# A change to a kernel

A Trainium2 kernel in raw Bass. Each change is traced through the code before it is run; then its result is given, and at the end why.

## The inputs

The reference program's inputs, by name, type and shape:

~~~text
L0_attn_x: float32 [1, 4096, 512]
L0_attn_w_qkv: float32 [1536, 512]
L0_attn_w_out: float32 [512, 512]
L0_attn_w_c1: float32 [128, 512]
L0_attn_w_c2: float32 [1, 128]
L0_ffn_w_gate: int8 [512, 2048]
L0_ffn_w_up: int8 [512, 2048]
L0_ffn_w_down: int8 [2048, 512]
L0_ffn_s_gate: float32 [2048]
L0_ffn_s_up: float32 [2048]
L0_ffn_s_down: float32 [512]
~~~

## The kernel

This version passes the check below. Parts that the changes do not touch are left out, as marked.

~~~python
from contextlib import ExitStack
import concourse.bass as bass
from concourse import mybir
F32 = mybir.dt.float32
F16 = mybir.dt.float16
BF16 = mybir.dt.bfloat16
I32 = mybir.dt.int32
ALU = mybir.AluOpType
ACT = mybir.ActivationFunctionType
AX = mybir.AxisListType
P = 128
EMB = 512
# ... lines 13 to 22 left out
NB = TILE // P
# ... lines 24 to 41 left out
def build(nc, x, xT, w_qkvT, w_outT, w_gate, w_up, w_down, s_gate, s_up, s_down, rope, mask_mid, mask_first, unit,
# ... lines 43 to 48 left out
    with ctx:
# ... lines 50 to 395 left out
        def _(sp):
# ... lines 397 to 500 left out
            def body(t, attn, ffn, more, first_x1=False):
                a, f = t, t - 1
                if attn:
# ... lines 504 to 519 left out
                    if more:
# ... lines 521 to 540 left out
        def _(pool):
# ... lines 542 to 641 left out
            def reload_columns(a):
                wait(proj_done, pool, a, NB - 1)
                pool.sem_inc(passed, 1)
                for src, dst, columns in ((w_gate, wg, slice(0, 2 * SWAPPED)), (w_up, wu, slice(0, SWAPPED))):
                    done(columns_in, pool.dma_start(dst[:, :, columns],
                                                    src.rearrange("(k p) n -> p k n", p=P)[:, :, columns]), 16)
            def split_low(a, j, ffn, parts=range(4)):
                for i in parts:
                    wait(qk_high, pool, a, 4 * j + i)
                    last = pool.tensor_tensor(*low_operands(j, i, ffn), ALU.subtract)
                    if i == 1 and not ffn:
                        last.then_inc(first_q_low, 1)
                if parts[-1] == 3:
                    done(qk_low, last, 1 if ffn or j > 2 else 3)
            def rope_sums(a, j, ffn):
                place = rope_place(j, ffn)
                wait(rope_read, pool, a, j)
                pool.tensor_tensor(place[0], place[0], place[1], ALU.subtract)
                done(rope_done, pool.tensor_tensor(place[2], place[2], place[3], ALU.add))
            def invert_deviation1(a, j):
                i = j % 2
                wait(ln1_chain, pool, a, 3 * j + 2)
                done(rstd1, pool.tensor_tensor(rstd[:, i:i + 1], mean_var[:, i, 1:2], half_power[:, :], ALU.pow))
            def first():
                a, ffn = 0, False
                rope_sums(a, 2, ffn)
                for s in range(STEPS):
                    split_probs(a, s, ffn)
                    if s == 0:
                        split_low(a, 2, ffn)
                    if s == 2:
                        rope_sums(a, 3, ffn)
                    if s in (3, 4):
                        split_low(a, 3, ffn, range(2 * (s - 3), 2 * (s - 2)))
                    if s in (9, 10, 12):
                        sum_w({9: 0, 10: 1, 12: 2}[s])
                invert_deviation1(a, 0)
                sum_second_x()
                invert_deviation1(a, 1)
                for i in range(FIRST_TURNED):
                    pool.wait_ge(first_probsT_in[i], 16 * STEPS // FIRST_TURNED)
                wait(pv_done, pool, a, STEPS - 5)
                for src, dst in ((w_gate, wg), (w_up, wu)):
                    pool.dma_start(dst[:, :, :], src.rearrange("(k p) n -> p k n", p=P)).then_inc(wffn_in, 16)
                sum_w(3)
                split_low(a + 1, 0, True, range(2))
                invert_deviation1(a, 2)
                split_low(a + 1, 0, True, range(2, 4))
                for j in range(2):
                    keep_x1(a, j, ffn)
                invert_deviation1(a, 3)
                for j in range(2, NB):
                    keep_x1(a, j, ffn)
            def body(t, attn, ffn, more, loads=False):
                a, f = t, t - 1
                if attn:
                    for j in range(1, NB):
                        split_low(a, j, ffn)
                for s in range(STEPS):
                    if attn and s:
                        split_probs(a, s - 1, ffn)
                    if s:
                        split_fuse(f, s - 1)
                    if attn and 5 <= s < 9:
                        add_out_weights(a, f, s - 5)
                    if attn and 11 <= s < 15:
                        add_front_o(a, f, s - 11)
                    if loads and s == 10:
                        lessen_v_weights()
                    if loads and s in (6, 8, 10, 12):
                        if s == 6:
                            wait(qk_low, pool, 0, NB - 1)
                            pool.sem_inc(passed, 1)
                            wait(pv_done, pool, 0, STEPS - 1)
                        part = slice((s // 2 - 3) * STEPS // 4, (s // 2 - 2) * STEPS // 4)
                        pool.dma_start(wd[:, part, :], w_down.rearrange("(s p) n -> p s n", p=P)[:, part, :])\
                            .then_inc(wd_in, 16)
                if attn:
                    split_probs(a, STEPS - 1, ffn)
                split_fuse(f, STEPS - 1)
# ... lines 722 to 728 stand in the diff
                for j in range(NB):
                    i = 2 + j % 2
                    wait(ln2_chain, pool, f, 4 * j + 3)
                    done(rstd2, pool.tensor_tensor(rstd[:, i:i + 1], mean_var[:, i, 1:2], half_power[:, :], ALU.pow))
                    if attn and j >= 2:
                        for kept in range(2 * j - 4, 2 * j - 2):
                            keep_x1(a, kept, ffn)
# ... lines 736 to 741 stand in the diff
            with pool.Fori(2, NT - 1) as t:
                body(t, True, True, True)
            body(NT - 1, True, True, False)
            body(NT, False, True, False)
        @block.tensor
        def _(pe):
            def product(dst, pairs, onto=False):
                for i, (lhsT, rhs) in enumerate(pairs):
                    last = pe.matmul(dst, lhsT, rhs, start=(i == 0 and not onto), stop=(i == len(pairs) - 1),
                                     skip_group_check=onto)
                return last
            def quarter(dst, lhsT, rhs, onto=False):
                return product(dst, [(lhsT[:, k, :], rhs[:, k, :]) for k in range(KC // 2)], onto)
            def qkv(j, part, dst, parts=range(KC)):
                cols = slice(part * EMB, (part + 1) * EMB)
                for k in parts:
                    last = pe.matmul(dst, xT_sb[:, j, k, :], wqkv[:, k, cols], start=(k == 0), stop=(k == KC - 1))
                return last
            def project_even(a, j, ffn, early=False, parts=range(KC)):
                wait_xT(pe, a, j)
                if parts[0]:
                    pass
                elif early:
                    wait(*((v_low, pe, a - 1, 2) if j == 0 else (proj_read, pe, a - 1, 0)))
                elif ffn:
                    wait(*((proj_read, pe, a - 1, 2 * j + 1) if j < 2 else (rope_read, pe, a, j - 2)))
                elif j == NB - 1:
                    wait(rope_read, pe, a, 0)
                even, _ = qk_banks(j, ffn)
                for k in parts:
                    pe.matmul(even, xT_sb[:, j, k, :], wqkv[:, k, 0:EMB], start=(k == 0), stop=(k == KC - 1))
            def project_odd(a, j, ffn, early=False, parts=range(KC)):
                if parts[0] == 0 and early:
                    wait(*((v_low, pe, a - 1, 2) if j == 0 else (v_low, pe, a - 1, 3)))
                if j == 0 and not ffn:
                    for k in parts:
                        pe.wait_ge(wq_odd_in[k], 16)
                        last = pe.matmul(qk_banks(j, ffn)[1], xT_sb[:, j, k, :], wqkv[:, k, EMB:2 * EMB], start=(k == 0),
                                         stop=(k == KC - 1))
                else:
                    last = qkv(j, 1, qk_banks(j, ffn)[1], parts)
                if parts[-1] == KC - 1:
                    done(qk_done, last)
            def pair_first(a, i):
                front_low, front_high, back_low, back_high = x_quarters(i)
                low_even, odd_less_even, high_even, high_odd = w_quarters()
                done(first_product, quarter(pair_banks(i)[2], front_low, low_even))
            def pair_second(a, i):
                front_low, front_high, back_low, back_high = x_quarters(i)
                low_even, odd_less_even, high_even, high_odd = w_quarters()
                done(second_product, quarter(pair_banks(i)[0], front_high, high_even))
            def pair_fifth(a, i):
                low_even, odd_less_even, high_even, high_odd = w_quarters()
                pe.wait_ge(w_summed, 4)
                done(fifth_product, quarter(pair_banks(i)[1], x_sums(i)[:, 1, :, :], odd_less_even))
            def pair_sixth(a, i):
                wait(products_kept, pe, a - 2, 4 * i)
                done(sixth_product, quarter(pair_banks(i)[2], x_sums(i)[:, 2, :, :], w_sums[:, 1, :, :], True))
            def pair_seventh(a, i):
                wait(products_kept, pe, a - 2, 4 * i + 2)
                done(seventh_product, quarter(pair_banks(i)[2], x_sums(i)[:, 0, :, :], w_sums[:, 2, :, :], True))
            def pair_third(a, i):
                low_even, odd_less_even, high_even, high_odd = w_quarters()
                wait(products_kept, pe, a - 2, 4 * i + 1)
                done(qk_done, quarter(pair_banks(i)[1], x_sums(i)[:, 3, :, :], high_odd, True))
            def pair_fourth(a, i):
                front_low, front_high, back_low, back_high = x_quarters(i)
                wait(products_kept, pe, a - 2, 4 * i + 3)
                done(qk_done, quarter(pair_banks(i)[2], back_high, w_sums[:, 0, :, :], True))
            def project_pair(a, i):
                for j in (2 * i, 2 * i + 1):
                    wait_xT(pe, a, j)
                wait(*((proj_read, pe, a - 1, NB - 1) if i == 0 else (down_read, pe, a - 2, NB - 1)))
                pair_first(a, i)
                wait(x_summed, pe, a - 1, 7)
                pair_fifth(a, i)
                pair_sixth(a, i)
                pair_second(a, i)
                pair_seventh(a, i)
                pair_third(a, i)
# ... lines 822 to 999 left out
            def spread_maximum(a):
                wait(xmax_found, pe, a - 1, 0)
                wait(proj_read, pe, a, 1)
                done(xmax_spread, pe.matmul(bank32[0][:, 0:P], free_view(next_max[:, :], [[0, P]]), unit_rows[:, :],
                                            start=True, stop=True))
            def down(f, j, attn):
                if j >= 2:
                    wait(down_read, pe, f, j - 2)
                elif attn:
                    wait(*((probs_ready, pe, f + 1, STEPS - 1) if j == 0 else (o_kept, pe, f + 1, STEPS // 2 - 1)))
                else:
                    wait(down_read, pe, f - 1, j + 2)
                if j == 0:
                    pe.wait_ge(wd_in, 4 * 16)
                rows = slice(j * P, (j + 1) * P)
                ending = not attn and j == NB - 1
                for cols in LAST_HALVES if ending else (slice(0, EMB),):
                    dst = bank32[LAST_BANKS[LAST_HALVES.index(cols)] if ending else DOWN_BANKS[j % 2]]
                    for s in range(STEPS):
                        if j == 0 and (s == 0 or s >= STEPS - 2):
                            wait(fuse_low, pe, f, STEPS - 3 if s == 0 else s)
                        for z in range(2):
                            last = pe.matmul(dst[:, cols], fuse[:, s, z, rows], wd[:, s, cols],
                                             start=(s == 0 and z == 0), stop=(s == STEPS - 1 and z == 1))
                    if ending and cols == LAST_HALVES[0]:
                        last.then_inc(last_half_done, 1)
                done(down_done, last)
# ... lines 1027 to 1046 left out
                project_v(a, 0, ffn)
                scores(a, 0, ffn)
                scores(a, 1, ffn)
                project_even(a, 3, ffn)
                for s in range(2, STEPS):
                    scores(a, s, ffn)
                    if s >= 8:
                        weigh_v(a, s - 8, ffn)
                    if s in (2, 3):
                        project_odd(a, 3, ffn, parts=halves[s - 2])
                    if 4 <= s < 10:
                        project_v(a, s // 2 - 1, ffn, halves[s % 2])
                    if s in (10, 11):
                        project_even(a + 1, 0, True, True, halves[s - 10])
                    if s == 12:
                        project_o(a, 0, ffn)
                    if s in (13, 14):
                        project_odd(a + 1, 0, True, True, halves[s - 13])
                    if s == 15:
                        project_even(a + 1, 1, True, True, halves[0])
                for s in range(8, STEPS):
                    weigh_v(a, s, ffn)
                    if s == 8:
                        project_even(a + 1, 1, True, True, halves[1])
                    if s == 9:
                        project_o(a, 1, ffn)
                    if s == 11:
                        project_odd(a + 1, 1, True, True)
                    if s == 13:
                        project_o(a, 2, ffn)
                    if s == 14:
                        project_v(a + 1, 0, True)
                project_early_pair(a + 1)
            def front(t, more, attn=True):
                a, f, ffn = t, t - 1, True
                if attn and is_early(a):
                    project_v(a, 1, ffn)
                    project_v(a, 2, ffn)
                    scores(a, 0, ffn)
                    scores(a, 1, ffn)
                    project_v(a, NB - 1, ffn)
                elif attn:
                    project_values(a)
                for s in range(STEPS):
                    gate_bank, up_bank = bank32[2 * (s % 2)], bank32[2 * (s % 2) + 1]
                    rows = slice(0, TILE)
                    if s == 0 and not attn:
                        wait(columns_in, pe, f - 1, 31)
                        wait(proj_read, pe, f, 1)
                        wait_x1T(pe, f, 0)
                        rows = slice(TILE // 2, TILE)
                        inner(wg, s, gate_bank, slice(0, TILE // 2))
                    if s == 0:
                        pe.wait_ge(wffn_in, 2 * 16)
                        for half in range(2):
                            wait_x1T(pe, f, half)
                    if s == 0:
                        wait(columns_in, pe, f - 1, 31)
                    if s >= 2:
                        wait(gated, pe, f, s - 2)
                    elif attn:
                        wait(*((v_low, pe, a, 2 * s + 1) if is_early(a) else (v_added, pe, a - 2, 2 * s + 1)))
                    elif s == 1:
                        wait(proj_read, pe, f, 3)
                    done(gate_done, inner(wg, s, gate_bank, rows))
                    if s >= 2:
                        wait(fused, pe, f, s - 2)
                    done(up_done, inner(wu, s, up_bank))
                    if attn:
                        if s == 0:
                            scores(a, 2, ffn)
                        if s % 2:
                            for done_s in (s - 3, s - 2):
                                if done_s >= 0:
                                    weigh_v(a, done_s, ffn)
                            for next_s in (s + 2, s + 3):
                                if next_s < STEPS:
                                    scores(a, next_s, ffn)
                if attn:
                    project_o_pair(a, 0)
# ... lines 1127 to 1140 stand in the diff
                    begin_values(a + 1)
            def last_body(t):
                front(t, False, False)
                back(t, False, False)
            halved_bodies(pe, first, front, back, last_body)
        @block.scalar
        def _(act):
            def copy(dst, src, scale=1.0):
                return act.activation(dst, src, ACT.Copy, scale=scale)
            def keep_fuse_high(f, s):
                wait(fused, act, f, s)
                done(fuse_high, copy(fuse[:, s, 0, :], ffn_tmp[:, s % 2, :]))
            def gate_tanh(f, s):
                wait(gate_done, act, f, s)
                if s >= 2:
                    wait(fuse_low, act, f, s - 2)
                done(tanh_done, act.activation(ffn_tmp[:, s % 2, :], bank32[2 * (s % 2)], ACT.Tanh,
                                                scale=tanh_scale[:, s:s + 1]))
            def split_high(a, j, ffn, parts=range(4)):
                wait(rope_done, act, a, j)
                if j >= 2:
                    wait_qkT(act, a, j - 2)
                for i in parts:
                    z, odd = i // 2, i % 2
                    src = free_view(rope_place(j, ffn)[2 * odd], [[HALF, HEADS], [0, 2], [1, HALF]], z * EMB // 2)
                    twice = slice(0, 2) if z == 0 else slice(0, 4, 2)
                    done(qk_high, copy(qk_split[j % 2][:, z, :, twice, odd * HALF:(odd + 1) * HALF], src))
            def keep_v(a, j, ffn):
                if ffn and not is_early(a):
                    if j == 0:
                        wait(pair_summed, act, a - 2, 3 * 1 + 2)
                    wait(proj_done, act, a - 1, j)
                    wait(v_added, act, a - 2, j)
                    done(v_high, copy(v_own[:, j, :, 0, :], v_rows(j).rearrange("p (h d) -> p h d", h=HEADS)))
                    return
                if ffn:
                    wait(proj_done, act, a - 1, j)
                elif j == 0:
                    act.wait_ge(v_setup, V_SETUP_STEPS)
                wait(v_done, act, a, j)
                done(v_high, copy(v_own[:, j, :, 0, :], v_bank(j, ffn).rearrange("p (h d) -> p h d", h=HEADS),
                                  v_scale[:, 1:2]))
            def keep_value_product(a, i, dst, src, n):
                wait(v_product[i], act, a - 2, n)
                done(v_products_kept[i], copy(dst, src, v_scale[:, 1:2]))
            def keep_values_first(a, i):
                keep_value_product(a, i, v_rows(2 * i)[:, 0:HALF_EMB], v_places(i)[3], V_FIRST)
            def keep_values_fifth(a, i):
                keep_value_product(a, i, v_rows(2 * i + 1)[:, HALF_EMB:], v_places(i)[1], V_FIFTH)
            def keep_values_sixth(a, i):
                keep_value_product(a, i, v_rows(2 * i)[:, HALF_EMB:], v_places(i)[3], V_SIXTH)
            def keep_values_seventh(a, i):
                keep_value_product(a, i, v_rows(2 * i + 1)[:, 0:HALF_EMB], v_places(i)[3], V_SEVENTH[i])
            def carry_v(a):
                wait(scale_chain, act, a - 1, 7)
                wait_v_cross(act, a - 1, NB - 1)
                copy(v_cross[0:WINDOW, 0, :, :, :].rearrange("p h z d -> p (h z d)"),
                     v_cross[0:WINDOW, NB, :, :, :].rearrange("p h z d -> p (h z d)"), carry_scale[0:WINDOW, :])
            def keep_first(a, i):
                wait(first_product, act, a - 1, turn_of(i))
                done(products_kept, copy(kept_products(i)[0], pair_banks(i)[2]))
            def keep_early(a):
                wait(first_product, act, a - 1, 0)
                copy(early_products[0], pair_banks(1)[0]).then_inc(early_kept, 1)
            def keep_fifth(a, i):
                wait(fifth_product, act, a - 1, turn_of(i))
                done(products_kept, copy(kept_products(i)[1], pair_banks(i)[1]))
            def keep_sixth(a, i):
                wait(sixth_product, act, a - 1, turn_of(i))
                done(products_kept, copy(kept_products(i)[2], pair_banks(i)[2]))
            def keep_seventh(a, i):
                wait(seventh_product, act, a - 1, turn_of(i))
                done(products_kept, copy(kept_products(i)[3], pair_banks(i)[2]))
            def load_v_weights(a):
                wait(pv_done, act, a, STEPS - 1)
                act.sem_inc(passed, 1)
                act.wait_ge(v_weights_kept, 3 * 16)
                done(v_weights_in, act.dma_start(v_cross[:, 1:NB, :, :, :].rearrange("p b h z d -> p b (h z d)").bitcast(F32),
                                                 kept_v_weights), 16)
            def keep_o_first(a, i):
# ... lines 1221 to 1275 left out
            def front(t, more, attn=True):
# ... lines 1277 to 1322 left out
                if attn:
                    for i in range(2):
                        keep_o_first(a, i)
                    if more and not is_early(a):
# ... lines 1327 to 1336 left out
            def back(t, more, attn=True):
                a, f, ffn = t, t - 1, True
                for j in range(2, NB):
                    if more and j == 2:
                        keep_first(a + 1, 0)
                    if more and j == 3:
# ... lines 1343 to 1345 left out
                if more:
# ... lines 1347 to 1372 left out
        def _(dve):
# ... lines 1374 to 1797 left out
            def front(t, more, attn=True):
# ... lines 1799 to 1830 left out
                if attn:
# ... lines 1832 to 1864 left out
                    if more:
# ... lines 1866 to 1870 left out
                if more:
# ... lines 1872 to 1876 left out
            def back(t, more):
# ... lines 1878 to 1880 left out
                if more:
# ... lines 1882 to 1884 left out
                if more:
# ... lines 1886 to 2010 left out
~~~

## The check

Each version is built for the chip and then run in the instruction-level simulator with its race detector on. The run must end, and the outputs must be finite and agree with the reference within bounds. A version can fail by a data race, a semaphore race, a deadlock, NaN or inf, wrong values, a read of memory that it has not written, or a refusal by the build. The simulator fills memory that was never written with NaN and refuses most reads of bytes that still belong to an earlier tile.

## Change 1, to the kernel above

~~~diff
--- before.py
+++ after.py
@@ -722,7 +722,7 @@
                 if attn:
                     for j in range(NB):
                         invert_deviation1(a, j)
-                        if j == 1:
+                        if j == 1 and not more:
                             reload_columns(a)
                 if loads:
                     add_v_weights()
@@ -736,6 +736,7 @@
                 if loads:
                     keep_v_weights()
                 if more:
+                    reload_columns(a)
                     split_low(a + 1, 0, ffn)
             first()
             body(1, True, True, True, True)
@@ -1127,14 +1128,13 @@
                     weigh_v(a, STEPS - 2, ffn)
                     weigh_v(a, STEPS - 1, ffn)
                     project_o_pair(a, 1)
-                for j in range(2):
+                for j in range(NB - 1):
                     down(f, j, attn)
+                    if more and j == 1:
+                        spread_maximum(a)
             def back(t, more, attn=True):
                 a, f = t, t - 1
-                if more:
-                    spread_maximum(a)
-                for j in range(2, NB):
-                    down(f, j, attn)
+                down(f, NB - 1, attn)
                 if more:
                     for i in range(2):
                         project_pair(a + 1, i)
~~~

### Trace

1. Hunks in diff order.
   - Pool `body`, `j == 1`: `reload_columns(a)` now runs there only when `not more`. It touches `proj_done`, `passed`, `columns_in`, and columns of `wg` and `wu`.
   - Pool `body` tail: with `more`, `reload_columns(a)` runs after the `rstd2` loop and `keep_v_weights`, before `split_low(a + 1, 0, ffn)`.
   - PE `front`: `down` runs for j = 0, 1, 2, with `spread_maximum(a)` after j = 1 when `more`.
   - PE `back`: only `down(f, 3, attn)` remains before the `more` block. Banks touched are `bank32[0]` and `DOWN_BANKS`.

2. PE order for a turn with `more`. Before: down 0, down 1, end of front, spread, down 2, down 3, `project_pair`. After: down 0, down 1, spread, down 2, end of front, down 3, `project_pair`. The stream is the same; only the cut between halves moves. `halved_bodies` is left out. If each front is followed by its own back, as `last_body` shows, no PE instruction changes neighbours.

3. PE with `more` false. Turn NT-1: down 0, 1, 2, then 3, no spread in either version. Turn NT: `front(t, False, False)` gives 0, 1, 2 and `back` gives 3. `ending = not attn and j == NB - 1` is still met only at j = 3, where `attn` reaches `back` as before. `last_half_done` increments once. `down_done` increments four times a turn.

4. Could the PE stall in the earlier half? `spread_maximum` waits `xmax_found` and `proj_read`, then writes `bank32[0]`. Those waits stood directly after down 1 already. `down(f, 2)` waits `down_read` for j = 0, also at its old position in the stream. No new wait cycle arises on this engine. `a` is `t` in both functions, so the indices agree for t = 1, a middle t and the last.

5. Pool count of reloads. Turn 1 (`more`, `loads`): one, at the tail. Turns 2 to NT-2: one each, at the tail. Turn NT-1 (`more` False): one, after j = 1. Turn NT: none, since `attn` and `more` are False. Each reload adds 2 x 16 = 32 to `columns_in`. The PE waits `wait(columns_in, pe, f - 1, 31)`; at turn 2 that is f - 1 = 0, one batch of 32, supplied at the end of turn 1. Totals are unchanged, and the full batch is awaited, so the two DMAs sharing the semaphore are safe.

6. Does the late reload overwrite something still needed? It keeps `wait(proj_done, pool, a, NB - 1)`, so it cannot start earlier than before. Its next printed reader is the PE's `inner(wg, s, gate_bank, rows)` at s = 0 of turn t+1, behind the `columns_in` wait. `wu` columns are read after the same wait. A later landing therefore delays the reader but cannot race it. A writer of these columns between the old and the new spot would already have had to be ordered with the DMA; the ACT and DVE lines are left out.

7. Does the late reload deadlock? Before it, Pool waits `ln2_chain` for j = 0..3 of f, which needs down 3 of f. Down 3 waits `down_read` of j = 1 and precedes the next front on the PE. The printed `columns_in` waits are all in `front` at s = 0, so downs 0..3 of turn t need only the previous batch. After the reload, Pool goes on to `split_low(a + 1, 0)`; the `proj_done` it awaits was produced before down 0. No cycle is visible.

8. What loses an ordering when `proj_done` is no longer awaited after j = 1? The following Pool work is `invert_deviation1(a, 2)` and `(a, 3)`, each with its own `ln1_chain` wait, at 3j + 2. It writes `rstd` columns 0 and 1, while the `rstd2` loop writes columns 2 and 3. `add_v_weights` in turn 1 formerly followed the wait; it now follows `ln1_chain` for j = 3, a chain over the last projected block, which should imply the same product. Its body and the chain's lines are left out. `keep_x1(a, 0..3)` comes later, also after that wait.

9. `passed` and `keep_v_weights`. The sum of `passed` per turn is the same, and no printed line waits on it. In turn 1 `keep_v_weights` now issues before the reload; the ACT waits `v_weights_kept` at 3 x 16, a separate semaphore, so the swapped issue order cannot satisfy a wait falsely. Operands and shapes of the DMA are unchanged, so legality and space stay as they were.

10. Weighing. The PE edit keeps the dynamic order, and the Pool edit only delays a DMA. The riskiest access is the late write of `wg` and `wu` columns against the next front, closed by `wait(columns_in, pe, f - 1, 31)`. The remaining doubt is a hidden ordering that leaned on the early `proj_done` wait, or on `halved_bodies`. The forecast is a pass.

Verdict before the run: it passes the check (chance of passing: 80 in 100).

### Result

The version passed the check. It also gave the right result on a Trainium2 chip.

## Why change 1 passed

A near version deadlocked:

~~~text
DeadlockException: Deadlock detected!
simulate(): machine quiescent with 21 timeline(s) still parked — deadlock:
  core 0 I-1477: parked on SemWait { wait: SyncWait { sync_type: semaphore, id: 119, ant_name: Some("fuse_high"), wait_mode: sem_ge_imm, wait_value: Some(113), wait_reg: None }, receive_overhead_ns: 35 }
  core 0 I-5805: parked on SemWait { wait: SyncWait { sync_type: semaphore, id: 144, ant_name: Some("columns_in"), wait_mode: sem_ge_imm, wait_value: Some(224), wait_reg: None }, receive_overhead_ns: 12 }
[cut]
~~~

From that version to this one:

~~~diff
--- before.py
+++ after.py
@@ -723,4 +723,6 @@
                     for j in range(NB):
                         invert_deviation1(a, j)
+                        if j == 1 and not more:
+                            reload_columns(a)
                 if loads:
                     add_v_weights()
~~~

The place most easily broken is the reload in the last turn with attention. Pool calls `body(NT - 1, True, True, False)`, so a reload placed only under `if more:` would be skipped there. The PE's last `front`, with `attn` False, still executes `wait(columns_in, pe, f - 1, 31)`. The line `if j == 1 and not more:` keeps one batch in that turn.

The near version lacked it. Each reload adds 2 x 16 = 32, and the parked wait asks for 224, seven batches. That fits NT = 8: the wait has f - 1 = 6, and turns 1 to 7 must each supply 32. Without the turn 7 reload, only 192 arrive. The `fuse_high` wait for 113 = 7 x 16 + 1 is likely Pool's `split_fuse` at f = 7, s = 0, starved because the PE has not done its gate product. These pairings are likely; the message names only semaphores and values.

In the other turns the reload is later but still before the next turn's Pool work, and the PE reads `wg` and `wu` only after the full count. The downs ahead of it do not wait for the new batch. The PE stream merely changes its cut. The deciding rule, that a wait needs all its increments, comes from the code's counts and the message.

The trace in hindsight. Step 5 decided it: it counted the turn NT-1 reload and the unchanged total, exactly what the near version lacked. Step 7 correctly kept the downs free of the new batch. Step 1 named only `bank32[0]` and `DOWN_BANKS`, but in turn NT down 3 has `ending` true and writes the banks of `LAST_BANKS`; this does not touch the verdict. No other printed claim is false. Step 2 rested on left-out `halved_bodies`. Step 7 took `ln2_chain` to depend on down 3, and step 8 took `ln1_chain` to imply the last projection; both lines are left out. The pass settles, for the simulator's run, the doubts about a hidden ordering and about `halved_bodies`; the chip run gave the right result but proves no ordering.

To carry over. When a refill moves under a flag that is false in the last producing turn, count its semaphore increments turn by turn against the last consumer's wait, and check that the excluded turn still issues its batch.
